# A change to a kernel

A Trainium2 kernel in Tile. Each change is traced through the code before it is run; then its result is given, and at the end why.

## The inputs

From the reference program:

~~~python
kernel_name = 'mk_sandwich_d1_jaxref_r4_343e3b'
_drawn_inputs = setup_inputs
def setup_inputs(seed: int=0):
    np.random.seed(seed)
    _w = jnp.asarray
    def _L0_attn_setup():
        import jax, jax.numpy as jnp
        import numpy as np
        H = 16
        G = 4
        THETA = 10000.0
        def _rope(x, cos, sin):
            x0 = x[..., ::2]
            x1 = x[..., 1::2]
            r0 = x0 * cos - x1 * sin
            r1 = x0 * sin + x1 * cos
            return jnp.stack([r0, r1], axis=-1).reshape(x.shape)
        key = jax.random.key(seed)
        ks = jax.random.split(key, 5)
        B, S, D = (2, 512, 256)
        return {'x': jax.random.normal(ks[0], (B, S, D), jnp.float32), 'Wq': jax.random.normal(ks[1], (D, D), jnp.float32) * 0.02, 'Wk': jax.random.normal(ks[2], (D, D // G), jnp.float32) * 0.02, 'Wv': jax.random.normal(ks[3], (D, D // G), jnp.float32) * 0.02, 'Wo': jax.random.normal(ks[4], (D, D), jnp.float32) * 0.02}
    _L0_attn_in = _L0_attn_setup()
    def _L0_ffn_setup():
        import jax, jax.numpy as jnp
        import numpy as np
        THRESH_FACTOR = 0.7
        def ternary_quantize(w):
            delta = THRESH_FACTOR * jnp.mean(jnp.abs(w))
            return jnp.where(w > delta, 1.0, jnp.where(w < -delta, -1.0, 0.0)).astype(w.dtype)
        key = jax.random.key(seed)
        k1, k2, k3 = jax.random.split(key, 3)
        B, S, D_IN, D_OUT = (8, 1024, 256, 256)
        inp = {'input': jax.random.normal(k1, (B, S, D_IN), dtype=jnp.float32), 'weight': jax.random.normal(k2, (D_OUT, D_IN), dtype=jnp.float32) * (1.0 / np.sqrt(D_IN)), 'alpha': jnp.ones((1,), dtype=jnp.float32), 'bias': jax.random.normal(k3, (D_OUT,), dtype=jnp.float32) * (1.0 / np.sqrt(D_IN))}
        return inp
    _L0_ffn_in = _L0_ffn_setup()
    _d = {'L0_attn_x': _L0_attn_in['x'], 'L0_attn_Wq': _L0_attn_in['Wq'], 'L0_attn_Wk': _L0_attn_in['Wk'], 'L0_attn_Wv': _L0_attn_in['Wv'], 'L0_attn_Wo': _L0_attn_in['Wo'], 'L0_ffn_weight': _L0_ffn_in['weight'], 'L0_ffn_alpha': _L0_ffn_in['alpha'], 'L0_ffn_bias': _L0_ffn_in['bias']}
    _x0 = _d['L0_attn_x']
    _d['L0_attn_x'] = jax.random.normal(jax.random.fold_in(jax.random.key(seed), 1), (8, 1024, 256), dtype=_x0.dtype)
    del _x0
    return _d
def setup_inputs(seed=0):
    import zlib
    import numpy as np
    out = dict(_drawn_inputs(seed))
    spreads = {}
    factors = {'L0_attn_Wq': 3.738, 'L0_attn_Wk': 3.697, 'L0_ffn_bias': 8.0}
    for name, (base, spread) in spreads.items():
        noise = np.random.default_rng([zlib.crc32(name.encode()), seed]).standard_normal(out[name].shape)
        drawn = base * np.exp(spread * noise) if base else spread * noise
        out[name] = jnp.asarray(drawn.astype(out[name].dtype))
    for name, factor in factors.items():
        out[name] = (out[name] * factor).astype(out[name].dtype)
    return out
~~~

## The kernel

This version passes the check below.

~~~python
from contextlib import ExitStack
import concourse.bass as bass
import concourse.tile as tile
from concourse import mybir
from concourse.masks import make_identity
from concourse._compat import with_exitstack
F32 = mybir.dt.float32
F32R = mybir.dt.float32r
AF = mybir.ActivationFunctionType
ALU = mybir.AluOpType
AX = mybir.AxisListType
PSUM = bass.MemoryType.PSUM
DRAM = bass.MemoryType.DRAM
P = 128
H = 16
HKV = 4
G = H // HKV
HD = 16
UT = 4
UQ = UT * P
EPS = 1e-5
THRESH_FACTOR = 0.7
@with_exitstack
def kernel_body(
    ctx: ExitStack,
    tc: tile.TileContext,
    x: bass.AP,
    w_q: bass.AP,
    w_k: bass.AP,
    w_v: bass.AP,
    w_o: bass.AP,
    ffn_w: bass.AP,
    alpha: bass.AP,
    bias: bass.AP,
    cos: bass.AP,
    sin: bass.AP,
    out: bass.AP,
):
    nc = tc.nc
    B, S, D = x.shape
    DK = HKV * HD
    ROT = D + DK
    QKV = ROT + DK
    ND = D // P
    NK = S // P
    UPB = S // UQ
    NU = B * UPB
    NROW = 3 * HD
    const = ctx.enter_context(tc.tile_pool(name="const", bufs=1))
    xp = ctx.enter_context(tc.tile_pool(name="xp", bufs=2))
    small = ctx.enter_context(tc.tile_pool(name="small", bufs=4))
    work = ctx.enter_context(tc.tile_pool(name="work", bufs=2))
    qkp = ctx.enter_context(tc.tile_pool(name="qkp", bufs=1))
    ep = ctx.enter_context(tc.tile_pool(name="ep", bufs=4))
    avp = ctx.enter_context(tc.tile_pool(name="avp", bufs=5))
    tailp = ctx.enter_context(tc.tile_pool(name="tailp", bufs=1))
    dram = ctx.enter_context(tc.tile_pool(name="dram", bufs=3, space=DRAM))
    ps_mx = ctx.enter_context(tc.tile_pool(name="ps_mx", bufs=2, space=PSUM))
    ps_e = ctx.enter_context(tc.tile_pool(name="ps_e", bufs=3, space=PSUM))
    ps_av = ctx.enter_context(tc.tile_pool(name="ps_av", bufs=1, space=PSUM))
    def load_x(u, tag, bufs):
        b, half = divmod(u, UPB)
        t = xp.tile([P, UT, D], F32, tag=tag, name=f"{tag}_{u}", bufs=bufs)
        nc.sync.dma_start(
            out=t, in_=x[b, half * UQ : (half + 1) * UQ, :].rearrange("(t p) d -> p t d", p=P)
        )
        return t
    x_sb = {0: load_x(0, "x", 2)}
    ident = const.tile([P, P], F32, name="ident")
    make_identity(nc, ident)
    mhalf = const.tile([P, 2], F32, name="mhalf")
    nc.gpsimd.memset(mhalf, -0.5)
    fill = const.tile([32, 2, P], F32, name="fill")
    for i, value in enumerate((0.0, -1.0)):
        nc.gpsimd.memset(fill[:, i, :], value)
    ident_r = const.tile([P, P], F32R, name="ident_r")
    nc.vector.tensor_copy(ident_r, ident)
    wqkv = tailp.tile([P, ND, QKV], F32, tag="hl0", name="wqkv")
    for src, lo, n in ((w_q, 0, D), (w_k, D, DK), (w_v, ROT, DK)):
        nc.sync.dma_start(
            out=wqkv[:, :, lo : lo + n], in_=src.rearrange("(c p) n -> p c n", p=P)
        )
    cos_sb = const.tile([P, NK, ROT // 2], F32, name="cos_sb")
    sin_sb = const.tile([P, NK, ROT], F32, name="sin_sb")
    fill_d = dram.tile([2, 32 * P], F32, tag="fill", name="fill_d", bufs=1)
    for half in range(UPB):
        ts = slice(half * UT, (half + 1) * UT)
        nc.sync.dma_start(out=cos_sb[:, ts, :], in_=cos[:, ts, :])
        nc.sync.dma_start(out=sin_sb[:, ts, :], in_=sin[:, ts, :])
        if half == 0:
            nc.sync.dma_start(out=fill_d.rearrange("i (p c) -> p i c", p=32), in_=fill)
            x_sb[1] = load_x(1, "x", 2)
    wo = tailp.tile([P, ND, D], F32, tag="hl1", name="wo")
    nc.sync.dma_start(out=wo, in_=w_o.rearrange("(c p) n -> p c n", p=P))
    bias_bc = const.tile([P, D], F32, name="bias_bc")
    nc.sync.dma_start(out=bias_bc, in_=bias.partition_broadcast(P))
    alpha_bc = const.tile([P, 1], F32, name="alpha_bc")
    nc.sync.dma_start(out=alpha_bc, in_=alpha.partition_broadcast(P))
    k_st, v_aug, q_st = [], [], []
    for i in range(2):
        q_st.append(const.tile([P, G, 2, UQ], F32R, name=f"q_st{i}"))
    for i in range(3):
        k_st.append(const.tile([P, 2, S], F32R, name=f"k_st{i}"))
        v_aug.append(const.tile([P, NK, HKV, 32], F32, name=f"v_aug{i}"))
    def fill_rows(st, value, lo, n):
        width = st.shape[1] * st.shape[2] * (st.shape[3] if len(st.shape) > 3 else 1)
        for a in range(2):
            dst = st[64 * a + lo : 64 * a + lo + n].bitcast(F32)
            nc.sync.dma_start(
                out=dst.rearrange("p j c t -> p (j c t)" if len(st.shape) > 3 else "p c t -> p (c t)"),
                in_=fill_d[value : value + 1, 0:width].to_broadcast([n, width]),
            )
    def fill_constant_parts(i):
        fill_rows(k_st[i], 1, NROW, 64 - NROW)
        nc.gpsimd.memset(v_aug[i], 1.0)
        if i == 1:
            fill_rows(q_st[i], 0, NROW, 64 - NROW)
    def split(eng, hi, lo, src):
        if eng is nc.vector:
            nc.scalar.copy(hi, src)
        else:
            eng.tensor_scalar(hi, src, 1.0, 0.0, ALU.mult, ALU.add)
        eng.tensor_tensor(lo, src, hi.bitcast(F32), ALU.subtract)
    def split_weights(w, name):
        parts = [const.tile(list(w.shape), F32R, name=name + l) for l in "hl"]
        split(nc.vector, parts[0], parts[1], w)
        return parts
    spare = [1]
    def psum(shape, name, dtype=F32):
        if spare[0]:
            spare[0] += 1
            if spare[0] % 5 < 2:
                return ps_mx.tile(shape, dtype, tag="sm", name=name)
        return ps_e.tile(shape, dtype, tag="se", name=name)
    wt = const.tile([P, ND, D], F32R, name="wt")
    def prepare_ffn_weight():
        ones = work.tile([P, P], F32, tag="qt", name="ones")
        nc.gpsimd.memset(ones, 1.0)
        fw = tailp.tile([P, ND, D], F32, tag="a0", name="fw")
        nc.sync.dma_start(out=fw, in_=ffn_w.rearrange("(c p) d -> p c d", p=P))
        part = small.tile([P, 1], F32, tag="part", name="part")
        nc.vector.tensor_reduce(part, fw, AX.XY, ALU.add, apply_absolute_value=True)
        tot = psum([P, 1], "tot")
        nc.tensor.matmul(tot, ones, part, start=True, stop=True)
        delta = small.tile([P, 2], F32, tag="delta", name="delta")
        nc.vector.tensor_scalar(
            delta[:, 0:1], tot, 1.0 / (D * D), THRESH_FACTOR, ALU.mult, ALU.mult
        )
        nc.vector.tensor_scalar(delta[:, 1:2], delta[:, 0:1], -1.0, None, ALU.mult)
        up = tailp.tile([P, ND, D], F32, tag="a1", name="up")
        down = tailp.tile([P, ND, D], F32, tag="x10", name="down")
        nc.vector.tensor_scalar(up, fw, delta[:, 0:1], None, ALU.is_gt)
        nc.vector.tensor_scalar(down, fw, delta[:, 1:2], None, ALU.is_lt)
        nc.vector.tensor_tensor(up, up, down, ALU.subtract)
        pt = psum([P, ND, D], "pt_w")
        for oc in range(ND):
            for dc in range(ND):
                nc.tensor.transpose(
                    pt[:, dc, oc * P : (oc + 1) * P], up[:, oc, dc * P : (dc + 1) * P], ident
                )
        nc.vector.tensor_copy(wt, pt)
    def ln_stats(src):
        mv = small.tile([P, 2, 2], F32, tag="mv", name="mv")
        for t in range(2):
            st = small.tile([P, 6], F32, tag="bnst", name="bnst")
            nc.vector.bn_stats(st, src[:, t, :])
            nc.vector.bn_aggr(mv[:, t, :], st)
        sc = small.tile([P, 2, 2], F32, tag="lnsc", name="lnsc")
        nc.gpsimd.tensor_scalar(sc[:, 1, :], mv[:, :, 1], EPS, 1.0, ALU.add, ALU.mult)
        nc.gpsimd.tensor_tensor(sc[:, 1, :], sc[:, 1, :], mhalf, ALU.pow)
        nc.gpsimd.tensor_scalar(sc[:, 0, :], mv[:, :, 0], -1.0, 0.0, ALU.mult, ALU.add)
        return sc
    def ln_apply(eng, dst, src, sc):
        for t in range(2):
            eng.tensor_scalar(
                dst[:, t, :],
                src[:, t, :],
                sc[:, 0, t : t + 1],
                sc[:, 1, t : t + 1],
                ALU.add,
                ALU.mult,
            )
    def transposed(src, tag, name):
        pt = psum([P, 2, ND, P], f"pt_{name}", F32R)
        for t in range(2):
            for c in range(ND):
                nc.tensor.transpose(pt[:, t, c, :], src[:, t, c * P : (c + 1) * P], ident_r)
        dst = work.tile([P, 2, ND, P], F32R, tag=tag, name=name)
        nc.scalar.copy(dst, pt.bitcast(F32))
        return dst
    TERMS = ((0, 0), (0, 1), (1, 0))
    def product(out, xt, t, w, terms=TERMS):
        steps = [(i, j, c) for i, j in terms for c in range(ND)]
        for k, (i, j, c) in enumerate(steps):
            nc.tensor.matmul(
                out, xt[i][:, t, c, :], w[j][:, c, :], start=(k == 0), stop=(k == len(steps) - 1)
            )
    dq = {}
    class Project:
        def __init__(self, u, ln_eng, eng):
            self.u, self.eng = u, eng
            self.b, self.half = divmod(u, UPB)
            self.xs, self.xt = [], {}
            if u != 1:
                xn_all = qkp.tile([P, UT, D], F32, tag="xn", name=f"xn_{u}")
                xs_all = qkp.tile([P, 2, UT, D], F32R, tag="hl", name=f"xs_{u}")
            for p in range(2):
                ts = slice(2 * p, 2 * p + 2)
                if u != 1:
                    xn, xs = xn_all[:, ts, :], xs_all[:, :, ts, :]
                else:
                    xn = tailp.tile([P, 2, D], F32, tag=f"xn{p}", name=f"xn_{u}_{p}")
                    xs = ep.tile([P, 2, 2, D], F32R, tag="e", name=f"xs_{u}_{p}")
                xin = x_sb[u][:, ts, :]
                ln_apply(ln_eng, xn, xin, ln_stats(xin))
                split(ln_eng, xs[:, 0], xs[:, 1], xn)
                self.xs.append(xs)
        def x(self, p, l):
            self.xt[p, l] = transposed(self.xs[p][:, l], f"xt{l}", f"xt{l}_{self.u}_{p}")
        def p(self, t):
            u, ts, eng = self.u, self.half * UT + t, self.eng
            if t == 0:
                self.rot = qkp.tile([P, UT, ROT], F32, tag="xn", name=f"rot_{u}")
            pq = psum([P, QKV], f"pq_{u}_{t}")
            product(pq, [self.xt[t // 2, l] for l in range(2)], t % 2, wqkv_s)
            nc.scalar.copy(
                v_aug[self.b % 3][:, ts, :, 0:HD],
                pq[:, ROT:].rearrange("p (r d) -> p r d", d=HD),
            )
            qk = pq[:, :ROT]
            if eng is not nc.vector:
                qk = work.tile([P, ROT], F32, tag="qk", name=f"qk_{u}_{t}")
                nc.scalar.copy(qk, pq[:, :ROT])
            rot = self.rot[:, t, :]
            eng.tensor_tensor(
                rot.rearrange("p (i e) -> p i e", e=2),
                qk.rearrange("p (i e) -> p i e", e=2),
                cos_sb[:, ts, :].unsqueeze(2).to_broadcast([P, ROT // 2, 2]),
                ALU.mult,
            )
            t2 = work.tile([P, ROT], F32, tag="t2", name=f"t2_{u}_{t}")
            eng.tensor_tensor(t2[:, 0::2], qk[:, 1::2], sin_sb[:, ts, 0::2], ALU.mult)
            eng.tensor_tensor(t2[:, 1::2], qk[:, 0::2], sin_sb[:, ts, 1::2], ALU.mult)
            eng.tensor_tensor(rot, rot, t2, ALU.add)
        def split(self, dst, pt, name):
            if self.eng is not nc.vector:
                qt = work.tile([P, UQ], F32, tag="qt", name=name)[: pt.shape[0]]
                if len(pt.shape) == 3:
                    qt = qt.rearrange("p (c k) -> p c k", c=ND)
                nc.scalar.copy(qt, pt)
                pt = qt
            split(self.eng, dst[:, 0], dst[:, 1], pt)
        def q(self, p):
            u = self.u
            if p == 0:
                self.hl = qkp.tile([P, 2, 3, UQ], F32R, tag="hl", name=f"hl_{u}")
            pt = psum([P, ND, 2 * P], f"ptq_{u}_{p}")
            for c in range(ND):
                for t in range(2):
                    nc.tensor.transpose(
                        pt[:, c, t * P : (t + 1) * P],
                        self.rot[:, 2 * p + t, c * P : (c + 1) * P],
                        ident,
                    )
            tok = slice(2 * p * P, 2 * (p + 1) * P)
            self.split(self.hl[:, :, 0:ND, tok], pt, f"qt_{u}_{p}")
        def k(self):
            u = self.u
            pt = psum([DK, UQ], f"ptk_{u}")
            for t in range(UT):
                nc.tensor.transpose(pt[:, t * P : (t + 1) * P], self.rot[:, t, D:ROT], ident)
            self.split(self.hl[:DK, :, ND, :], pt, f"kt_{u}")
            if u > 0:
                self.k_over_dram()
        def k_over_dram(self):
            u = self.u
            dk = dram.tile([2, DK, UQ], F32, tag="dk", name=f"dk_{u}")
            nc.sync.dma_start(
                out=dk.rearrange("l p t -> p l t"), in_=self.hl[:DK, :, ND, :].bitcast(F32)
            )
            dq[u] = dram.tile([2, P, ND, UQ], F32, tag="dq", name=f"dq_{u}")
            nc.sync.dma_start(
                out=dq[u].rearrange("l p c t -> p l c t"), in_=self.hl[:, :, 0:ND, :].bitcast(F32)
            )
            keys = slice(self.half * UQ, (self.half + 1) * UQ)
            src = dk.rearrange("l (r a d) t -> a l d r t", a=2, d=HD)
            for a in range(2):
                for band, l in enumerate((0, 0, 1)):
                    row = 64 * a + HD * band
                    nc.sync.dma_start(
                        out=k_st[self.b % 3][row : row + HD, :, keys].bitcast(F32), in_=src[a, l]
                    )
    def stack_first(pr):
        sel = ep.tile([P, 2, G, P], F32R, tag="e", name="sel")
        nc.vector.memset(sel.bitcast(F32), 0.0)
        rows = sel.rearrange("p l j (a b d) -> p l j a b d", a=2, d=HD)
        eye = ident.rearrange("p (a j d) -> p j a d", a=2, d=HD)
        for j in range(G):
            nc.vector.tensor_copy(
                rows[:, 0, j, :, 0:3:2, :],
                eye[:, j].unsqueeze(2).to_broadcast([P, 2, 2, HD]),
            )
            nc.vector.tensor_copy(rows[:, 1, j, :, 1, :], eye[:, j])
        selk = ep.tile([DK, 2, 2, P], F32R, tag="e", name="selk")
        nc.vector.memset(selk.bitcast(F32), 0.0)
        rows = selk.rearrange("p l r (a b d) -> p l r a b d", a=2, d=HD)
        eye = ident[:DK, :DK].rearrange("p (r a d) -> p r a d", a=2, d=HD)
        for r in range(2):
            nc.vector.tensor_copy(
                rows[:, 0, r, :, 0:2, :], eye[:, r].unsqueeze(2).to_broadcast([DK, 2, 2, HD])
            )
            nc.vector.tensor_copy(rows[:, 1, r, :, 2, :], eye[:, r])
        return sel, selk
    def pick_rows(pr, sels):
        sel, selk = sels
        def picked(weights, parts, name):
            ps = psum([P, UQ], name)
            for l in range(2):
                nc.tensor.matmul(ps, weights[l], parts[l], start=(l == 0), stop=(l == 1))
            return ps
        for r in range(2):
            ps = picked(
                [selk[:, l, r, :] for l in range(2)],
                [pr.hl[:DK, l, ND, :] for l in range(2)],
                f"pk_{r}",
            )
            for a in range(2):
                rows = slice(64 * a, 64 * a + NROW)
                (nc.vector.tensor_copy, nc.scalar.copy)[a](k_st[0][rows, r, 0:UQ], ps[rows])
        for j in range(G):
            for c in range(ND):
                ps = picked(
                    [sel[:, l, j, :] for l in range(2)],
                    [pr.hl[:, l, c, :] for l in range(2)],
                    f"pq_{j}_{c}",
                )
                (nc.vector.tensor_copy, nc.scalar.copy)[c](q_st[0][:, j, c, :], ps)
    def stack_queries(u):
        for a in range(2):
            for band, l in enumerate((0, 1, 0)):
                row = 64 * a + HD * band
                nc.sync.dma_start(
                    out=q_st[u % 2][row : row + HD].bitcast(F32),
                    in_=dq[u][l, 64 * a : 64 * a + 64].rearrange("(j d) c t -> d j c t", d=HD),
                )
        if u > 1:
            fill_rows(q_st[u % 2], 0, NROW, 2)
    mx = {}
    def max_step(k):
        if k < 2 * NK:
            q, m = divmod(k, UT)
            return q % 2, q // 2 * UT + m
        return divmod(k, NK)
    def max_half(k, r2):
        i, m = max_step(k)
        u, j = divmod(i, G)
        ch, t = divmod(m, UT)
        ks = k_st[(u // UPB) % 3]
        if m == 0 and r2 == 0:
            mx[i] = small.tile([P, 2, UT, 2, 2], F32, tag="mx", name=f"mx_{i}")
        sc = ps_mx.tile([P, 2, 512], F32, tag="sm", name=f"sm_{i}_{m}_{r2}")
        for a in range(2):
            rows = slice(64 * a, 64 * a + 64)
            nc.tensor.matmul(
                sc[:, a, :],
                q_st[u % 2][rows, j, r2, t * P : (t + 1) * P],
                ks[rows, r2, ch * 512 : (ch + 1) * 512],
                start=True,
                stop=True,
            )
        nc.vector.tensor_reduce(mx[i][:, ch, t, :, r2], sc, AX.X, ALU.max)
    mhl = {}
    def shift_split(i):
        m = mx.pop(i)
        mc = small.tile([P, UT, 2, 2], F32, tag="mc", name=f"mc_{i}")
        nc.vector.tensor_tensor(mc, m[:, 0], m[:, 1], ALU.max)
        hl = mhl[i] = small.tile([P, UT, 2, 2, 2], F32R, tag="mhl", name=f"mhl_{i}")
        nc.vector.tensor_copy(hl[:, :, :, 0, :], mc)
        nc.vector.tensor_tensor(
            hl[:, :, :, 1, :], mc, hl[:, :, :, 0, :].bitcast(F32), ALU.subtract
        )
    def shift_rows(i):
        u, j = divmod(i, G)
        hl = mhl.pop(i)
        pm = psum([8, UQ], f"pm_{i}", F32R)
        for t in range(UT):
            nc.tensor.transpose(
                pm[:, t * P : (t + 1) * P],
                hl[:, t].rearrange("p a l r -> p (a l r)"),
                ident_r,
            )
        mh = work.tile([8, UQ], F32, tag="mh", name=f"mh_{i}")
        nc.scalar.copy(mh, pm.bitcast(F32))
        for a in range(2):
            for l in range(2):
                row, src = 64 * a + NROW + l, 4 * a + 2 * l
                nc.sync.dma_start(
                    out=q_st[u % 2][row : row + 1, j, :, :].bitcast(F32), in_=mh[src : src + 2, :]
                )
    es, av_ps, av_sb = {}, {}, {}
    def exp_half(n, r2):
        i, kt = divmod(n, NK)
        u, j = divmod(i, G)
        ks = k_st[(u // UPB) % 3]
        e = es[n, r2] = ep.tile([P, 2, 512], F32, tag="e", name=f"e_{i}_{kt}_{r2}")
        for a in range(2):
            rows = slice(64 * a, 64 * a + 64)
            sc = ps_e.tile([P, 512], F32, tag="se", name=f"se_{i}_{kt}_{r2}_{a}")
            nc.tensor.matmul(
                sc,
                ks[rows, r2, kt * P : (kt + 1) * P],
                q_st[u % 2][rows, j, r2, :],
                start=True,
                stop=True,
            )
            nc.scalar.activation(e[:, a, :], sc, AF.Exp, scale=1.0 / D**0.5)
    def av_step(n):
        i, kt = divmod(n, NK)
        u, j = divmod(i, G)
        va = v_aug[(u // UPB) % 3]
        if kt == 0:
            av_ps[0] = ps_av.tile([P, UQ], F32, tag="av", name=f"av_{i}")
        e = [es.pop((n, r2)) for r2 in range(2)]
        for r in (1, 2, 3, 0):
            nc.tensor.matmul(
                av_ps[0][32 * r : 32 * r + 32, :],
                va[:, kt, r, :],
                e[r // 2][:, r % 2, :],
                start=(kt == 0),
                stop=(kt == NK - 1),
            )
        if kt == NK - 1:
            a = avp.tile([P, UQ], F32, tag="avsb", name=f"avsb_{i}")
            nc.scalar.copy(a, av_ps[0])
            av_sb[u, j] = a
    class Tail:
        def __init__(self, u, eng):
            self.u, self.eng = u, eng
            self.xr = load_x(u, "xr", 1)
            self.on, self.hl, self.xt, self.x1 = {}, {}, {}, {}
        def n(self, t):
            u, p = self.u, t // 2
            pt = psum([P, G, HKV, 32], f"po_{u}_{t}")
            for j in range(G):
                nc.tensor.transpose(
                    pt[:, j].rearrange("p r d -> p (r d)"),
                    av_sb[u, j][:, t * P : (t + 1) * P],
                    ident,
                )
            rec = small.tile([P, G, HKV], F32, tag="rec", name=f"rec_{u}_{t}")
            nc.vector.reciprocal(rec, pt[:, :, :, HD])
            if t % 2 == 0:
                self.on[p] = tailp.tile([P, 2, D], F32, tag=f"xn{p}", name=f"on_{u}_{p}")
            nc.vector.tensor_tensor(
                self.on[p][:, t % 2, :].rearrange("p (r j d) -> p j r d", r=HKV, d=HD),
                pt[:, :, :, 0:HD],
                rec.unsqueeze(3).to_broadcast([P, G, HKV, HD]),
                ALU.mult,
            )
            if t % 2:
                self.split(p, self.on[p])
        def split(self, p, src):
            hl = tailp.tile([P, 2, 2, D], F32R, tag=f"hl{p}", name=f"hl_{self.u}_{p}")
            split(self.eng, hl[:, 0], hl[:, 1], src)
            self.hl[p] = hl
        def o(self, p, l):
            self.xt[p, l] = transposed(self.hl[p][:, l], f"ot{l}", f"ot{l}_{self.u}_{p}")
        x = o
        def w(self, p):
            u, eng, ts = self.u, self.eng, slice(2 * p, 2 * p + 2)
            pa = psum([P, 2, D], f"pa_{u}_{p}")
            for t in range(2):
                product(pa[:, t, :], [self.xt[p, l] for l in range(2)], t, wo_s)
            a = tailp.tile([P, 2, D], F32, tag=f"a{p}", name=f"a_{u}_{p}")
            nc.scalar.copy(a, pa)
            ln_apply(eng, a, a, ln_stats(a))
            x1 = self.x1[p] = tailp.tile([P, 2, D], F32, tag=f"x1{p}", name=f"x1_{u}_{p}")
            eng.tensor_tensor(x1, a, self.xr[:, ts, :], ALU.add)
            xn = tailp.tile([P, 2, D], F32, tag=f"xn{p}", name=f"xn_{u}_{p}")
            ln_apply(eng, xn, x1, ln_stats(x1))
            self.split(p, xn)
        def f(self, p):
            u, eng = self.u, self.eng
            pf = psum([P, 2, D], f"pf_{u}_{p}")
            for t in range(2):
                product(
                    pf[:, t, :], [self.xt[p, l] for l in range(2)], t, [wt], ((0, 0), (1, 0))
                )
            f = tailp.tile([P, 2, D], F32, tag=f"a{p}", name=f"f_{u}_{p}")
            nc.scalar.activation(f, pf, AF.Identity, scale=alpha_bc)
            eng.tensor_tensor(f, f, bias_bc.unsqueeze(1).to_broadcast([P, 2, D]), ALU.add)
            ln_apply(eng, f, f, ln_stats(f))
            eng.tensor_tensor(self.x1[p], self.x1[p], f, ALU.add)
            b, half = divmod(u, UPB)
            lo = half * UQ + 2 * p * P
            nc.sync.dma_start(
                out=out[b, lo : lo + 2 * P, :].rearrange("(t p) d -> p t d", p=P), in_=self.x1[p]
            )
    LEAD = 13
    SPU = G * NK
    NSTEP = NU * SPU
    todo = {}
    def at(step, f, *args):
        assert step >= -LEAD
        todo.setdefault(step, []).append((f, args))
    projects, tails = {}, {}
    def begin_project(u, ln_eng=nc.gpsimd, eng=nc.gpsimd):
        projects[u] = Project(u, ln_eng, eng)
    def begin_tail(u, eng=nc.gpsimd):
        tails[u] = Tail(u, eng)
    def part(of, u, name, *args):
        getattr(of[u], name)(*args)
    wo_s = []
    def prepare_weights():
        wo_s.extend(split_weights(wo, "wo"))
        prepare_ffn_weight()
    def load(u):
        x_sb[u] = load_x(u, "x", 2)
    P_PARTS = (
        (13, "x", 0, 0), (14, "x", 0, 1), (18, "x", 1, 0), (22, "x", 1, 1), (23, "p", 0),
        (24, "p", 1), (25, "p", 2), (26, "p", 3), (29, "q", 0), (30, "q", 1), (32, "k"),
    )
    T_PARTS = (
        (2, "n", 0), (3, "n", 1), (4, "n", 2), (5, "n", 3), (6, "o", 0, 0), (7, "o", 0, 1),
        (8, "w", 0), (9, "o", 1, 0), (10, "o", 1, 1), (11, "w", 1), (15, "x", 0, 0),
        (16, "x", 0, 1), (17, "f", 0), (19, "x", 1, 0), (20, "x", 1, 1), (21, "f", 1),
    )
    for k, (_, *p) in enumerate(P_PARTS):
        at(-LEAD + k // 2, part, projects, 1, *p)
        at((-3, -3, -2, -2, -1, -1, -1, -1, 2, 3, 4)[k], part, projects, 2, *p)
    at(-LEAD + 6, stack_queries, 1)
    at(-LEAD + 6, begin_project, 2)
    at(-LEAD + 6, prepare_weights)
    at(-LEAD + 9, fill_constant_parts, 1)
    at(-LEAD + 9, fill_constant_parts, 2)
    for u in range(3, NU):
        start = SPU * (u - 3)
        at(start - 3, load, u)
        at(start + 5, begin_project, u)
        for k, *p in P_PARTS:
            at(start + k, part, projects, u, *p)
    for u in range(2, NU):
        at(SPU * (u - 1) + 1, stack_queries, u)
    for u in range(NU - 1):
        start = SPU * (u + 1)
        at(start + 1, begin_tail, u)
        for k, *p in T_PARTS:
            at(start + k, part, tails, u, *p)
    with tc.manual_schedule(engines={mybir.EngineType.PE}):
        begin_project(0, nc.vector, nc.vector)
        wqkv_s = split_weights(wqkv, "wqkv")
        fill_constant_parts(0)
        for _, *p in P_PARTS[:8]:
            part(projects, 0, *p)
        begin_project(1, nc.vector)
        sels = stack_first(projects[0])
        for _, *p in P_PARTS[8:]:
            part(projects, 0, *p)
        pick_rows(projects[0], sels)
        load(2)
        spare[0] = 0
        due = {}
        for n in range(-LEAD, NSTEP + 1):
            k = n + LEAD
            for r2 in range(2):
                if 0 <= n < NSTEP:
                    exp_half(n, r2)
                if k < NSTEP:
                    max_half(k, r2)
                if r2 == 0 and n > 0:
                    av_step(n - 1)
            if k < NSTEP:
                i, m = max_step(k)
                if m == NK - 1:
                    shift_split(i)
                    due[k + (2 if i else 1)] = i
            if k in due:
                shift_rows(due.pop(k))
            for f, args in todo.pop(n, ()):
                f(*args)
        assert not todo and not due
        spare[0] = 1
        begin_tail(NU - 1, nc.vector)
        for _, *p in T_PARTS:
            part(tails, NU - 1, *p)
def _tables(S, D, DK):
    import numpy as np
    inv = np.float32(1.0) / np.float32(10000.0) ** (
        np.arange(0, D, 2, dtype=np.float32) / np.float32(D)
    )
    ang = np.arange(S, dtype=np.float32)[:, None] * inv[None, :]
    ang = np.concatenate([ang] + [ang[:, : HD // 2]] * (DK // HD), axis=1)
    c, s = np.cos(ang), np.sin(ang)
    sin = np.stack([-s, s], axis=-1).reshape(S, D + DK)
    return [
        np.ascontiguousarray(a.reshape(S // P, P, -1).transpose(1, 0, 2)).astype(np.float32)
        for a in (c, sin)
    ]
_INS = [
    "L0_attn_x",
    "L0_attn_Wq",
    "L0_attn_Wk",
    "L0_attn_Wv",
    "L0_attn_Wo",
    "L0_ffn_weight",
    "L0_ffn_alpha",
    "L0_ffn_bias",
]
def kernel(**inputs):
    import numpy as np
    import concourse.bacc as bacc
    from concourse.bass_utils import run_bass_kernel_spmd
    nc = bacc.Bacc("TRN2", target_bir_lowering=False, num_devices=1)
    given = {name: np.ascontiguousarray(inputs[name]) for name in _INS}
    shape = given["L0_attn_x"].shape
    cos, sin = _tables(shape[1], shape[2], given["L0_attn_Wk"].shape[1])
    given["rope_cos"], given["rope_sin"] = cos, sin
    arrays, args = {}, []
    for name, a in given.items():
        arrays[f"in_{name}"] = a
        args.append(
            nc.dram_tensor(
                f"in_{name}", a.shape, mybir.dt.from_np(a.dtype), kind="ExternalInput"
            ).ap()
        )
    args.append(nc.dram_tensor("out_x", shape, F32, kind="ExternalOutput").ap())
    with tile.TileContext(nc, schedule_with_timeline_sim=True) as tc:
        kernel_body(tc, *args)
    r = run_bass_kernel_spmd(nc, [arrays], core_ids=[0])
    return r.results[0]["out_x"]
~~~

## The check

Each version is built for the chip and then run in the instruction-level simulator with its race detector on. The run must end, and the outputs must be finite and agree with the reference within bounds. A version can fail by a data race, a semaphore race, a deadlock, NaN or inf, wrong values, a read of memory that it has not written, or a refusal by the build. The simulator fills memory that was never written with NaN and refuses most reads of bytes that still belong to an earlier tile. Tile gives a tile its slot at its first write; tiles of one tag take their slots in the order in which the code first writes them, while other ready work may be reordered; a deadlock over slots is found when the kernel is built. The race detector takes semaphore waits and drains, with what follows from them, as order. Queue order serves between TensorE's matmuls and transposes, except in the row-tile case below; on another engine it does not order a compute instruction's write after an earlier compute instruction's read, whatever the distance. It also counts as data races, when nothing orders them, two engines on one PSUM bank and 32-partition quadrant, reads included; two matmuls from different row tiles of one tiling mode into one bank and quadrant; and two Pool instructions in which different Q7 cores both read or both write the same 16 partitions, the cores being counted from each operand's start partition. A wait on an engine's compute instruction covers its earlier compute instructions. Most reads of SBUF or PSUM bytes last written under another tensor's name are refused, padding included.

## Change 1, to the kernel above

~~~diff
--- before.py
+++ after.py
@@ -61,9 +61,9 @@
     def load_x(u, tag, bufs):
         b, half = divmod(u, UPB)
         t = xp.tile([P, UT, D], F32, tag=tag, name=f"{tag}_{u}", bufs=bufs)
-        nc.sync.dma_start(
-            out=t, in_=x[b, half * UQ : (half + 1) * UQ, :].rearrange("(t p) d -> p t d", p=P)
-        )
+        src = x[b, half * UQ : (half + 1) * UQ, :].rearrange("(t p) d -> p t d", p=P)
+        for ts in (slice(0, 2), slice(2, 4)) if u == 0 else (slice(0, 4),):
+            nc.sync.dma_start(out=t[:, ts, :], in_=src[:, ts, :])
         return t
     x_sb = {0: load_x(0, "x", 2)}
     ident = const.tile([P, P], F32, name="ident")
@@ -198,23 +198,28 @@
     dq = {}
     class Project:
         def __init__(self, u, ln_eng, eng):
-            self.u, self.eng = u, eng
+            self.u, self.ln_eng, self.eng = u, ln_eng, eng
             self.b, self.half = divmod(u, UPB)
-            self.xs, self.xt = [], {}
+            self.xt, self.sc = {}, {}
             if u != 1:
-                xn_all = qkp.tile([P, UT, D], F32, tag="xn", name=f"xn_{u}")
-                xs_all = qkp.tile([P, 2, UT, D], F32R, tag="hl", name=f"xs_{u}")
-            for p in range(2):
-                ts = slice(2 * p, 2 * p + 2)
-                if u != 1:
-                    xn, xs = xn_all[:, ts, :], xs_all[:, :, ts, :]
-                else:
-                    xn = tailp.tile([P, 2, D], F32, tag=f"xn{p}", name=f"xn_{u}_{p}")
-                    xs = ep.tile([P, 2, 2, D], F32R, tag="e", name=f"xs_{u}_{p}")
-                xin = x_sb[u][:, ts, :]
-                ln_apply(ln_eng, xn, xin, ln_stats(xin))
-                split(ln_eng, xs[:, 0], xs[:, 1], xn)
-                self.xs.append(xs)
+                xn = qkp.tile([P, UT, D], F32, tag="xn", name=f"xn_{u}")
+                xs = qkp.tile([P, 2, UT, D], F32R, tag="hl", name=f"xs_{u}")
+                self.xn = [xn[:, 2 * p : 2 * p + 2, :] for p in range(2)]
+                self.xs = [xs[:, :, 2 * p : 2 * p + 2, :] for p in range(2)]
+            else:
+                self.xn = [
+                    tailp.tile([P, 2, D], F32, tag=f"xn{p}", name=f"xn_{u}_{p}") for p in range(2)
+                ]
+                self.xs = [
+                    ep.tile([P, 2, 2, D], F32R, tag="e", name=f"xs_{u}_{p}") for p in range(2)
+                ]
+        def stats(self, p):
+            self.sc[p] = ln_stats(x_sb[self.u][:, 2 * p : 2 * p + 2, :])
+        def norm(self, p):
+            xin = x_sb[self.u][:, 2 * p : 2 * p + 2, :]
+            ln_apply(self.ln_eng, self.xn[p], xin, self.sc[p])
+        def split_x(self, p):
+            split(self.ln_eng, self.xs[p][:, 0], self.xs[p][:, 1], self.xn[p])
         def x(self, p, l):
             self.xt[p, l] = transposed(self.xs[p][:, l], f"xt{l}", f"xt{l}_{self.u}_{p}")
         def p(self, t):
@@ -290,7 +295,7 @@
                     nc.sync.dma_start(
                         out=k_st[self.b % 3][row : row + HD, :, keys].bitcast(F32), in_=src[a, l]
                     )
-    def stack_first(pr):
+    def row_pickers():
         sel = ep.tile([P, 2, G, P], F32R, tag="e", name="sel")
         nc.vector.memset(sel.bitcast(F32), 0.0)
         rows = sel.rearrange("p l j (a b d) -> p l j a b d", a=2, d=HD)
@@ -311,30 +316,31 @@
             )
             nc.vector.tensor_copy(rows[:, 1, r, :, 2, :], eye[:, r])
         return sel, selk
-    def pick_rows(pr, sels):
-        sel, selk = sels
-        def picked(weights, parts, name):
+    class PickRows:
+        def __init__(self, pr, sels):
+            self.pr, (self.sel, self.selk) = pr, sels
+        def picked(self, weights, parts, name):
             ps = psum([P, UQ], name)
             for l in range(2):
                 nc.tensor.matmul(ps, weights[l], parts[l], start=(l == 0), stop=(l == 1))
             return ps
-        for r in range(2):
-            ps = picked(
-                [selk[:, l, r, :] for l in range(2)],
-                [pr.hl[:DK, l, ND, :] for l in range(2)],
+        def k(self, r):
+            ps = self.picked(
+                [self.selk[:, l, r, :] for l in range(2)],
+                [self.pr.hl[:DK, l, ND, :] for l in range(2)],
                 f"pk_{r}",
             )
             for a in range(2):
                 rows = slice(64 * a, 64 * a + NROW)
                 (nc.vector.tensor_copy, nc.scalar.copy)[a](k_st[0][rows, r, 0:UQ], ps[rows])
-        for j in range(G):
-            for c in range(ND):
-                ps = picked(
-                    [sel[:, l, j, :] for l in range(2)],
-                    [pr.hl[:, l, c, :] for l in range(2)],
-                    f"pq_{j}_{c}",
-                )
-                (nc.vector.tensor_copy, nc.scalar.copy)[c](q_st[0][:, j, c, :], ps)
+        def q(self, j, c):
+            ps = self.picked(
+                [self.sel[:, l, j, :] for l in range(2)],
+                [self.pr.hl[:, l, c, :] for l in range(2)],
+                f"pqs_{j}_{c}",
+            )
+            copy = nc.vector.tensor_copy if j < 1 and c == 0 else nc.scalar.copy
+            copy(q_st[0][:, j, c, :], ps)
     def stack_queries(u):
         for a in range(2):
             for band, l in enumerate((0, 1, 0)):
@@ -505,7 +511,11 @@
         todo.setdefault(step, []).append((f, args))
     projects, tails = {}, {}
     def begin_project(u, ln_eng=nc.gpsimd, eng=nc.gpsimd):
-        projects[u] = Project(u, ln_eng, eng)
+        pr = projects[u] = Project(u, ln_eng, eng)
+        for p in range(2):
+            pr.stats(p)
+            pr.norm(p)
+            pr.split_x(p)
     def begin_tail(u, eng=nc.gpsimd):
         tails[u] = Tail(u, eng)
     def part(of, u, name, *args):
@@ -525,14 +535,20 @@
         (8, "w", 0), (9, "o", 1, 0), (10, "o", 1, 1), (11, "w", 1), (15, "x", 0, 0),
         (16, "x", 0, 1), (17, "f", 0), (19, "x", 1, 0), (20, "x", 1, 1), (21, "f", 1),
     )
-    for k, (_, *p) in enumerate(P_PARTS):
+    x_parts, p_parts = [p for _, *p in P_PARTS[:4]], [p for _, *p in P_PARTS[4:8]]
+    q_parts = [p for _, *p in P_PARTS[8:]]
+    first = lambda name, *args: getattr(picks[0], name)(*args)
+    for k, f in enumerate((("q", 1, 0), ("q", 1, 1), ("q", 2, 0), ("q", 2, 1), ("q", 3, 0), ("q", 3, 1))):
+        at(-LEAD + (0, 0, 3, 4, 5, 6)[k], first, *f)
+    for k, p in enumerate(p_parts[1:] + q_parts):
         at(-LEAD + k // 2, part, projects, 1, *p)
-        at((-3, -3, -2, -2, -1, -1, -1, -1, 2, 3, 4)[k], part, projects, 2, *p)
-    at(-LEAD + 6, stack_queries, 1)
-    at(-LEAD + 6, begin_project, 2)
+    at(-LEAD + 3, stack_queries, 1)
+    at(-LEAD + 4, begin_project, 2)
     at(-LEAD + 6, prepare_weights)
     at(-LEAD + 9, fill_constant_parts, 1)
     at(-LEAD + 9, fill_constant_parts, 2)
+    for k, p in enumerate(x_parts + p_parts + q_parts):
+        at((-3, -3, -2, -2, -1, -1, -1, -1, 2, 3, 4)[k], part, projects, 2, *p)
     for u in range(3, NU):
         start = SPU * (u - 3)
         at(start - 3, load, u)
@@ -546,38 +562,70 @@
         at(start + 1, begin_tail, u)
         for k, *p in T_PARTS:
             at(start + k, part, tails, u, *p)
-    with tc.manual_schedule(engines={mybir.EngineType.PE}):
-        begin_project(0, nc.vector, nc.vector)
+    def step(n):
+        k = n + LEAD
+        for r2 in range(2):
+            if 0 <= n < NSTEP:
+                exp_half(n, r2)
+            if k < NSTEP:
+                max_half(k, r2)
+            if r2 == 0:
+                if k in due:
+                    shift_rows(due.pop(k))
+                for f, args in todo.pop(n, ()):
+                    f(*args)
+                if n > 0:
+                    av_step(n - 1)
+        if k < NSTEP:
+            i, m = max_step(k)
+            if m == NK - 1:
+                shift_split(i)
+                due[k + (3 if i else 1)] = i
+    E = mybir.EngineType
+    due, picks = {}, []
+    with tc.manual_schedule(engines={E.PE, E.DVE, E.Activation, E.Pool}):
+        sels = row_pickers()
+        first_two = projects[0], projects[1] = [
+            Project(u, nc.vector, e) for u, e in enumerate((nc.vector, nc.gpsimd))
+        ]
+        p0, p1 = first_two
+        for f in (p0.stats, p0.norm, p0.split_x):
+            for p in range(2):
+                f(p)
         wqkv_s = split_weights(wqkv, "wqkv")
         fill_constant_parts(0)
-        for _, *p in P_PARTS[:8]:
+        for p in x_parts:
             part(projects, 0, *p)
-        begin_project(1, nc.vector)
-        sels = stack_first(projects[0])
-        for _, *p in P_PARTS[8:]:
-            part(projects, 0, *p)
-        pick_rows(projects[0], sels)
+        p0.p(0)
+        p1.stats(0)
+        p1.stats(1)
+        p0.p(1)
+        p1.norm(0)
+        p1.norm(1)
+        p0.p(2)
+        p1.split_x(0)
+        p1.split_x(1)
+        p0.q(0)
+        p0.p(3)
+        p1.x(0, 0)
+        p1.x(0, 1)
+        p0.k()
+        p0.q(1)
+        p1.x(1, 0)
+        p1.x(1, 1)
+        picks.append(PickRows(p0, sels))
+        for r in range(2):
+            picks[0].k(r)
+        for c in range(ND):
+            picks[0].q(0, c)
+        p1.p(0)
         load(2)
         spare[0] = 0
-        due = {}
-        for n in range(-LEAD, NSTEP + 1):
-            k = n + LEAD
-            for r2 in range(2):
-                if 0 <= n < NSTEP:
-                    exp_half(n, r2)
-                if k < NSTEP:
-                    max_half(k, r2)
-                if r2 == 0 and n > 0:
-                    av_step(n - 1)
-            if k < NSTEP:
-                i, m = max_step(k)
-                if m == NK - 1:
-                    shift_split(i)
-                    due[k + (2 if i else 1)] = i
-            if k in due:
-                shift_rows(due.pop(k))
-            for f, args in todo.pop(n, ()):
-                f(*args)
+        for n in range(-LEAD, 0):
+            step(n)
+    with tc.manual_schedule(engines={E.PE}):
+        for n in range(0, NSTEP + 1):
+            step(n)
         assert not todo and not due
         spare[0] = 1
         begin_tail(NU - 1, nc.vector)
~~~

### Trace

1. Hunks in order.
 - `load_x`: for `u == 0` two DMAs, `t[:, 0:2]` and `t[:, 2:4]`. Tag `x`, same bytes.
 - `Project`: the constructor only makes tiles. `stats`, `norm` and `split_x` do the work. Tags `xn` and `hl` of `qkp`, `xn{p}` of `tailp`, `e` of `ep`, `lnsc`.
 - `stack_first` becomes `row_pickers` (two `e` tiles).
 - `pick_rows` becomes `PickRows.k/q`. The `q` copies go to ScalarE except for `j < 1 and c == 0`.
 - `begin_project` calls the three parts.
 - The timetable: six `first` entries for `picks[0].q`; project 1 parts, `stack_queries(1)` and `begin_project(2)` move.
 - The main body: `step(n)`, a prologue with PE, DVE, Activation and Pool in manual order, then the rest with PE only. `due` goes from 2 to 3.

2. `load_x` split. The halves are disjoint and together cover `UT = 4`. `p0.stats(0)` reads only 0:2. Closed by `for ts in (slice(0, 2), slice(2, 4))`.

3. Tag `e`, four slots. Does the prologue overfill it? First writes: `sel`, `selk`, then `xs_1_0` and `xs_1_1` in `p1.split_x`. That is four. `exp_half` first writes at n = 0. By then `sel` was last read at step -7 and `xs_1_*` by `p1.x(1, 1)`. No wait can turn back here.

4. Tag `xn` of `qkp`, one slot: `xn_0`, `rot_0`, `rot_1`, `xn_2`. `rot_0` is first written in `p0.p(0)`, after `p0.split_x`, the last reader of `xn_0`. `rot_1` is first written in `p1.p(0)`, after `p0.k()` and `p0.q(1)`, the last readers of `rot_0`. `xn_2` comes at step -9, after `p1.k` at -11. In code order each release precedes the next first write.

5. Tag `hl` of `qkp`, one slot: `xs_0`, `hl_0`, `hl_1`, `xs_2`. `hl_0` is first written in `p0.q(0)`, after all four `p0.x` parts, so `xs_0` is free. Is `hl_0` free before `hl_1`?
 - `p_parts[1:] + q_parts` is p1, p2, p3, q0, q1, k at `-LEAD + k // 2`: p(1), p(2) at -13; p(3), q(0) at -12; q(1), k at -11.
 - The picks sit at `-LEAD + (0, 0, 3, 4, 5, 6)[k]`: q(1,0), q(1,1) at -13; q(2,0) at -10; q(2,1) at -9; q(3,0) at -8; q(3,1) at -7.
 - Each pick reads `self.pr.hl[:, l, c, :]` with `pr = p0`, which is `hl_0`. Its last reader is therefore the matmul of q(3,1) at -7.
 - `hl_1` is first written at -12, by the Pool `tensor_scalar(hi, ...)` in `p1.q(0)`, project 1 having `eng = nc.gpsimd`.
 So that Pool write must wait for a PE matmul five steps later in code. In the earlier version `pick_rows` finished with `hl_0` before project 1's `q`. This alone is a long wait, not yet a cycle: the question is whether PE can reach q(3,1) while Pool stands.

6. What stops behind Pool? For project 1, `Project.split` first makes `work.tile([P, UQ], F32, tag="qt")` and fills it by `nc.scalar.copy(qt, pt)`; `work` has two buffers. ScalarE order, manual in the prologue:
 - -12: copy to `qt_1_0` (first slot).
 - -11: copy to `qt_1_1` (second slot), then copy to `kt_1`, a third `qt` tile.
 No earlier tile holds the tag, since project 0 runs on VectorE, and `ones` comes only at -7. `kt_1` needs `qt_1_0` released. Its readers are the two Pool instructions of q(0)'s split, which write `hl_1` and stand. So ScalarE stands at the `kt_1` copy, and everything after it on that engine stands too.

7. Can PE still reach q(3,1)? `spare[0] = 0`, so `psum` gives `ps_e` tag `se`, three slots. From step -13 on, the order is: `pqs_1_0`, `pqs_1_1`, `pq_1_1`, `pq_1_2`, `pq_1_3`, `ptq_1_0`, `ptq_1_1`, `ptk_1`, `pqs_2_0`, `pqs_2_1`, `pqs_3_0`, `pqs_3_1`.
 - Tiles through `ptq_1_1` are emptied by ScalarE copies before the `kt_1` copy, so they release.
 - `ptk_1` is held, its reader being that standing copy.
 - `pqs_2_0` and `pqs_2_1` take the other two slots. Their copies are `nc.scalar.copy`, since `j = 2` fails `j < 1`, and they lie behind `kt_1` on ScalarE.
 - `pqs_3_0` needs a fourth slot, and none comes free.
 PE, also in manual order, stops at the first matmul of q(3,0), before q(3,1).

8. The cycle: `kt_1` copy (ScalarE) waits for slot `qt`, held until q(0)'s split on Pool; that waits for `hl_0`'s release; that waits for the matmuls of q(3,0) and q(3,1) on PE; q(3,0) waits for a `se` slot, held until ScalarE passes the `kt_1` copy. Would VectorE break it? It empties only `sm` tiles of `max_half`; these are in `ps_mx`, another tag, and free no `se` slot. Would a reorder break it? ScalarE and PE are both listed in `engines={E.PE, E.DVE, E.Activation, E.Pool}`, and the whole stretch -13 to -1 is inside that block. No timing enters, so it holds on every run.

9. Remaining places, briefly. `max_half` at k = 4..7 reads `q_st[0]` j = 1, written by q(1,0) and q(1,1) at -13, traced after the r2 = 0 half of k = 0, which reads j = 0. At k = 8 (n = -5) keys 512 onward of `k_st[0]` come from `k_over_dram` of project 1, traced at -11, so the writer precedes the reader. `shift_rows` stays ahead of its `exp_half` for the first units: i = 0, with offset 1, ends at k = 11, due 12, n = -1, and `exp_half(0)` follows at n = 0; i = 1, with `due` 3, ends at k = 15, due 18, n = 5, and its `exp_half` starts at n = 8. `lnsc` has four slots, and four statistics are alive at most. Operand engines and memories are as before: Pool still reads SBUF copies, not PSUM.

10. Weighing: data order and values show no fault in what is printed. The slot cycle of step 8 is certain given the manual order, and is met when slots are assigned, before any simulation. The forecast is that the build finds a deadlock.

Verdict before the run: it deadlocks (chance of passing: 7 in 100).

### Result

The version deadlocked.

~~~text
DeadlockException: Deadlock detected!
Tile xr_1_3267 (needed by I-3268, InstDMACopy from kernel.py::66) is waiting for a slot of tag 'xr' of pool 'xp' (bufs=1); all of that tag's slots are held by xr_0_1939.
Tile x_4_1795 (needed by I-1796, InstDMACopy from kernel.py::66) is waiting for a slot of tag 'x' of pool 'xp' (bufs=2); all of that tag's slots are held by x_2_390, x_3_671.
Tile hl_1_458 (needed by I-466, InstTensorScalarPtr from kernel.py::122) is waiting for a slot of tag 'hl' of pool 'qkp' (bufs=1); all of that tag's slots are held by hl_0_293.
Tile kt_1_490 (needed by I-491, InstTensorCopy from kernel.py::255) is waiting for a slot of tag 'qt' of pool 'work' (bufs=2); all of that tag's slots are held by qt_1_0_464, qt_1_1_481.
Tile pqs_3_0_575 (needed by I-576, InstMatmult from kernel.py::325) is waiting for a slot of tag 'se' of pool 'ps_e' (bufs=3); all of that tag's slots are held by pqs_2_0_512, pqs_2_1_531, ptk_1_485.
If the tiles on a line above must be live at the same time, raise bufs= for their tag or give some of them another tag.
  line 675, in kernel: with tile.TileContext(nc, schedule_with_timeline_sim=True) as tc:
~~~

## Trying a fix

Steps 5 to 8 found it: I-466's `hl_1_458` against `hl_0_293`, I-491's `kt_1_490` against two `qt` holders, I-576's `pqs_3_0_575` against three `se` holders. The setting-off line is the picks' timetable, `(0, 0, 3, 4, 5, 6)`; all six picks must precede project 1's `q(0)`.

~~~diff
--- before.py
+++ after.py
@@ -540,5 +540,5 @@
     first = lambda name, *args: getattr(picks[0], name)(*args)
     for k, f in enumerate((("q", 1, 0), ("q", 1, 1), ("q", 2, 0), ("q", 2, 1), ("q", 3, 0), ("q", 3, 1))):
-        at(-LEAD + (0, 0, 3, 4, 5, 6)[k], first, *f)
+        at(-LEAD + (0, 0, 0, 0, 1, 1)[k], first, *f)
     for k, p in enumerate(p_parts[1:] + q_parts):
         at(-LEAD + k // 2, part, projects, 1, *p)
~~~

The picks are registered before project 1's parts, so at -12 both matmuls of `q(3, 1)` precede `p1.q(0)` on PE. Their `se` tiles are emptied by ScalarE copies ahead of `kt_1`; `hl_0` is then released without waiting on Pool's write of `hl_1`. No tile or buffer is added, and `sel` is freed earlier. Six `se` tiles now pass at -13, each with earlier readers. The remaining risk is a race in the changed prologue that the deadlock hid. Chance of passing: 85 in 100.

The patched version passed the check.

The pass confirms that the slot cycle is gone and that no race hid behind it in the simulator; the patched version was not run on a chip. The patch cures the fault. It gives up the spread of the last four picks over steps -10 to -7 and keeps the rest of the change.

"all six picks must precede project 1's `q(0)`" is too strong: the order suffices, but a later pick that PE can still reach would also release `hl_0`.

## Why change 1 failed

Tile gives a tile its slot at its first write, so in a one-slot tag that write waits for the last read of the tile before. The wait becomes a deadlock when the manual order puts that read behind work that itself needs the waiting engine. Before the change `pick_rows` was traced ahead of all of project 1's `q` and `k` parts, which protected these lines.

On a chip. The build stops while the instructions are being ordered, so no program exists and nothing reaches a chip.

The trace in hindsight. The forecast was right, and steps 5, 6 and 7 decided it; what they say of the order holds.

Step 8 is false in one clause: VectorE "empties only `sm` tiles of `max_half`". With `spare[0] = 0`, `prepare_ffn_weight` at -7 has VectorE read `tot` and `pt_w` from `se`. Both come after q(3,1) in code, so they free nothing and the cycle stands.

Step 9 is false where it says that "Operand engines and memories are as before". In `PickRows.q` the three copies with `c == 0` and `j` from 1 to 3 moved from VectorE to ScalarE, as step 1 says. That is why the copies of `pqs_2_0` and `pqs_3_0` stand behind the `kt_1` copy.

The data-order findings of step 9 could not be tested in the version that deadlocked. The patched version passed with those places unchanged, which agrees with them.

To carry over. When reads of a tile are moved to later steps, check whether the last of them still precedes the first write that needs its slot; if it does not, follow the engines held in manual order and the slots of the other tags to see whether that read can still be reached.
